# A change to a kernel

A Trainium2 kernel in raw Bass. Each change is traced through the code before it is run; then its result is given, and at the end why.

## The inputs

The reference program's inputs, by name, type and shape:

~~~text
r_bottom_output: float32 [2048, 128]
ids: int32 [2048, 26]
tbl_0: float32 [1250, 128]
tbl_1: float32 [12500, 128]
tbl_2: float32 [1250, 128]
tbl_3: float32 [12500, 128]
tbl_4: float32 [125000, 128]
tbl_5: float32 [1250, 128]
tbl_6: float32 [1000, 128]
tbl_7: float32 [1250, 128]
tbl_8: float32 [12500, 128]
tbl_9: float32 [1250, 128]
tbl_10: float32 [12500, 128]
tbl_11: float32 [12500, 128]
tbl_12: float32 [1250, 128]
tbl_13: float32 [12500, 128]
tbl_14: float32 [1000, 128]
tbl_15: float32 [12500, 128]
tbl_16: float32 [12500, 128]
tbl_17: float32 [1000, 128]
tbl_18: float32 [1250, 128]
tbl_19: float32 [1250, 128]
tbl_20: float32 [1000, 128]
tbl_21: float32 [1000, 128]
tbl_22: float32 [1250, 128]
tbl_23: float32 [1250, 128]
tbl_24: float32 [1250, 128]
tbl_25: float32 [1250, 128]
W_top1: float32 [479, 512]
b_top1: float32 [512]
W_top2: float32 [512, 256]
b_top2: float32 [256]
W_top3: float32 [256, 1]
~~~

## The kernel

This version passes the check below.

~~~python
import concourse.bass as bass
import numpy as np
from concourse import mybir
from contextlib import ExitStack
P = 128
BATCH = 2048
TILES = BATCH // P
D = 128
TABLES = 26
SLOTS = TABLES + 1
PAD = 32
NG = SLOTS - 1
HALF = SLOTS // 2
PAIRS = SLOTS * (SLOTS - 1) // 2
N1, N2 = 512, 256
C1 = N1 // P
PARTS = 2
ALWAYS = 16
SOMETIMES = 4
HOT = TABLES - ALWAYS
HOT_BASE = HOT - SOMETIMES
FOUR = 4
BLOCKS = P // PAD
TILE_COLUMNS = BLOCKS * (1 + ALWAYS // FOUR)
BOTTOM_SLOT = ALWAYS + SOMETIMES
ROWS = 128
RING = 5
XTILES = 4
WIDE = 2 * P
STAGES = 5
ONEHOTS = 3
BOTTOMS = 6
PIECE_MAX = 4
PAIR = 2
HALF_ROWS = PAIR * PAD
GROUPS_PER_BLOCK = PAD // 4
CHUNKS = [min(P, PAIRS - P * c) for c in range(-(-PAIRS // P))]
GROUPS = TILES // 2
HOTS = [HOT_BASE, HOT, HOT, HOT, HOT_BASE, HOT, HOT, HOT]
FIRST = [sum(HOTS[:n]) for n in range(GROUPS + 1)]
LOOKUPS = [(n, u) for n in range(GROUPS) for u in range(HOTS[n])]
UNITS = []
for _t in range(TILES):
    if HOTS[_t // 2] == HOT_BASE:
        UNITS.append((_t, None))
    UNITS += [(_t, _j) for _j in range(BLOCKS)]
UNITS_OF = {b: [n for n, (t, j) in enumerate(UNITS) if BLOCKS * t + (j or 0) == b] for b in range(TILES * BLOCKS)}
JOBS = [(2 * m, 2 * m + 1) for m in range(GROUPS - 1)] + [(TILES - 2,), (TILES - 1,)]
JOB_OF = {t: (g, tiles.index(t)) for g, tiles in enumerate(JOBS) for t in tiles}
def hot_slot(u):
    return BOTTOM_SLOT + 1 + u if u < HOT_BASE else ALWAYS + u - HOT_BASE
def pieces(chunks):
    count = -(-chunks // PIECE_MAX)
    return [-(-chunks * h // count) for h in range(count + 1)]
def pick(rows):
    order = sorted(range(TABLES), key=lambda f: (rows[f], f))
    return order[:HOT], sorted(order[HOT:])
def features(hot, gathered):
    return [1 + f for f in gathered + hot[HOT_BASE:]] + [0] + [1 + f for f in hot[:HOT_BASE]]
def pair_row(a, b):
    f, g = min(a, b), max(a, b)
    return f * SLOTS - f * (f + 1) // 2 + g - f - 1
def folded_pairs():
    out = []
    for e in range(HALF, HALF + PAIRS):
        r, c = e // NG, e % NG
        if c >= HALF - r:
            out.append((HALF - r, c + 1))
        else:
            out.append((HALF + r, HALF + 1 + r + c))
    return out
def build(nc, table, rows_in, hot_ids, hot_tables, bottom_t, w1, b1, w2, row_vecs, out):
    fp32, fp32r, i16, i32 = mybir.dt.float32, mybir.dt.float32r, mybir.dt.int16, mybir.dt.int32
    ALU = mybir.AluOpType
    ACT = mybir.ActivationFunctionType
    HC = [t.shape[1] // D for t in hot_tables]
    HC_MAX = max(HC)
    PIECE = [pieces(c) for c in HC]
    FIRST_PIECE = [sum(len(p) - 1 for p in PIECE[:u]) for u in range(HOT + 1)]
    PIECE_OF = [(u, h) for u in range(HOT) for h in range(len(PIECE[u]) - 1)]
    ASKED = [(i, u, h) for i, (n, u) in enumerate(LOOKUPS) for h in range(len(PIECE[u]) - 1)]
    ASKED_AT = {(i, h): p for p, (i, u, h) in enumerate(ASKED)}
    PRODUCTS = [[PARTS * sum(HC[:u]) for u in range(h + 1)] for h in HOTS]
    SLICES = BLOCKS * 2
    with ExitStack() as ctx:
        def sb(name, shape, dt=fp32):
            return ctx.enter_context(nc.sbuf_tensor(name, shape, dt))
        def ps(name, shape, dt=fp32):
            return ctx.enter_context(nc.psum_tensor(name, shape, dt))
        def sem(name):
            return ctx.enter_context(nc.semaphore(name))
        ident = sb("ident", [P, P])
        rows_sb = sb("rows_sb", [P, (TILES + 1) * TILE_COLUMNS], i32)
        idx = rows_sb[:, 0:TILES * TILE_COLUMNS]
        X = sb("X", [P, RING, BLOCKS, D])
        XT = sb("XT", [P, XTILES, P, PAD])
        ids_wide = sb("ids_wide", [ROWS, HOT, WIDE], i16)
        row_number = sb("row_number", [P, HC_MAX], i16)
        row_value = sb("row_value", [P, HC_MAX])
        stage_sb = sb("stage_sb", [ROWS, STAGES * PIECE_MAX * D])
        stage = [stage_sb[:, PIECE_MAX * D * s:PIECE_MAX * D * (s + 1)] for s in range(STAGES)]
        tab = [sb(f"tab{u}", [ROWS, PARTS, HC[u] * D], fp32r) for u in range(HOT)]
        onehot = [sb(f"onehot{s}", [ROWS, PIECE_MAX, WIDE], fp32r) for s in range(ONEHOTS)]
        bottomT = sb("bottomT", [P, BOTTOMS, P])
        gram_sb = sb("gram_sb", [P, NG, PAD])
        Z = sb("Z", [P, NG, PAD])
        folded = sb("folded", [P, HALF + 1, NG])
        fill_mask = sb("fill_mask", [P, HALF - 1, HALF - 1])
        w1_sb = sb("w1_sb", [P, len(CHUNKS) + 1, N1])
        w2_sb = sb("w2_sb", [P, C1, N2])
        b1_sb = sb("b1_sb", [P, C1])
        vec_sb = sb("vec_sb", [P, 2, N2])
        h1T = stage_sb[:, 0:C1 * 2 * P].rearrange("p (c s) -> p c s", c=C1)
        zt_at = [C1 * 2 * P + len(CHUNKS) * 2 * P * s for s in range(3)]
        ZT = [stage_sb[:, zt_at[s]:zt_at[s + 1]].rearrange("p (c t s) -> p c t s", t=2, s=P) for s in range(2)]
        h2 = sb("h2", [P, N2])
        y = sb("y", [P, TILES])
        xt_ps = [ps(f"xt_ps{b}", [P, 512]) for b in range(2)]
        gram_ps = ps("gram_ps", [P, 2, 512])
        hot_ps = [ps(f"hot_ps{b}", [P, 512]) for b in range(2)]
        zh_ps = ps("zh_ps", [P, 512])
        h1_ps = ps("h1_ps", [P, 512])
        rows_loaded = sem("rows_loaded")
        idx_ready = sem("idx_ready")
        gathered = [sem(f"gathered{g}") for g in range(RING)]
        ids_low_in = sem("ids_low_in")
        ids_high_in = sem("ids_high_in")
        stage_in = [sem(f"stage_in{s}") for s in range(STAGES)]
        bottom_in = [sem(f"bottom_in{s}") for s in range(BOTTOMS // 2)]
        w1_in = sem("w1_in")
        w2_in = sem("w2_in")
        b1_in = sem("b1_in")
        vecs_in = sem("vecs_in")
        ident_zero = sem("ident_zero")
        ident_ready = sem("ident_ready")
        mask_ones = sem("mask_ones")
        mask_ready = sem("mask_ready")
        rows_counted = sem("rows_counted")
        row_values = sem("row_values")
        pads_zero = sem("pads_zero")
        part0 = sem("part0")
        part1 = sem("part1")
        onehot_ready = sem("onehot_ready")
        piece_used = sem("piece_used")
        hot_full = sem("hot_full")
        hot_placed = sem("hot_placed")
        bottom_placed = sem("bottom_placed")
        xt_full = sem("xt_full")
        xt_moved = [sem(f"xt_moved{b}") for b in range(2)]
        gram_full = sem("gram_full")
        gram_kept = sem("gram_kept")
        z_ready = sem("z_ready")
        folded_high = sem("folded_high")
        folded_all = sem("folded_all")
        zt_full = sem("zt_full")
        zt_moved = sem("zt_moved")
        h1_full = sem("h1_full")
        h1_moved = sem("h1_moved")
        h2_full = sem("h2_full")
        h2_moved = sem("h2_moved")
        prod_done = sem("prod_done")
        y_out = sem("y_out")
        block = ctx.enter_context(nc.Block())
        def wait(eng, s, value):
            if value > 0:
                eng.wait_ge(s, value)
        def zt_bank(t):
            return zh_ps if t < TILES - 1 else xt_ps[0]
        def h1_bank(g, c):
            if g < len(JOBS) - 1:
                return h1_ps[:, 2 * P * (c % 2):2 * P * (c % 2) + P * len(JOBS[g])]
            return (h1_ps, xt_ps[1], hot_ps[0], hot_ps[1])[c][:, 0:P]
        def slice_of(b):
            n = b // SLICES + 1
            if n == GROUPS:
                return n, 0, 0
            return n, PRODUCTS[n][-1] * (b % SLICES) // SLICES, PRODUCTS[n][-1] * (b % SLICES + 1) // SLICES
        def ended(b):
            n, low, high = slice_of(b)
            return [FIRST[n] + u for u in range(HOTS[n % GROUPS]) if low < PRODUCTS[n % GROUPS][u + 1] <= high]
        def pieces_ended(b):
            n, low, high = slice_of(b)
            return [ASKED_AT[FIRST[n] + u, h] for u in range(HOTS[n % GROUPS]) for h in range(len(PIECE[u]) - 1)
                    if low < PRODUCTS[n % GROUPS][u] + PARTS * PIECE[u][h + 1] <= high]
        def is_last(p):
            i, u, h = ASKED[p]
            return h == len(PIECE[u]) - 2
        def wait_bottom(eng, t):
            eng.wait_ge(bottom_in[t // 2 % 3], 16 * (t // BOTTOMS + 1))
        @block.sync
        def _(sp):
            LOW = HOT // 2
            def load_low_ids(n):
                if n > 0:
                    sp.wait_ge(onehot_ready, ASKED_AT[FIRST[n - 1] + LOW, 0])
                sp.dma_start(ids_wide[:, 0:LOW, :], hot_ids[n:n + 1, 0:LOW, :].to_broadcast([ROWS, LOW, WIDE])
                             ).then_inc(ids_low_in, 16)
            def load_high_ids(n):
                wait(sp, onehot_ready, ASKED_AT[FIRST[n], 0])
                sp.dma_start(ids_wide[:, LOW:HOTS[n], :],
                             hot_ids[n:n + 1, LOW:HOTS[n], :].to_broadcast([ROWS, HOTS[n] - LOW, WIDE])
                             ).then_inc(ids_high_in, 16)
            def load_piece(q):
                u, h = PIECE_OF[q]
                begin, end = PIECE[u][h], PIECE[u][h + 1]
                wait(sp, part1, q - STAGES + 1)
                sp.dma_start(stage[q % STAGES][:, 0:D * (end - begin)], hot_tables[u][:, D * begin:D * end]
                             ).then_inc(stage_in[q % STAGES], 16)
            def load_bottom(k):
                slot = k % (BOTTOMS // 2)
                if k >= BOTTOMS // 2:
                    sp.wait_ge(h1_full, C1 * (k - BOTTOMS // 2 + 1))
                    sp.wait_ge(bottom_placed, 2 * (k - BOTTOMS // 2 + 1))
                sp.dma_start(bottomT[:, 2 * slot:2 * slot + 2, :], bottom_t[:, 2 * k:2 * k + 2, :]
                             ).then_inc(bottom_in[slot], 16)
            sp.dma_start(rows_sb[:], rows_in).then_inc(rows_loaded, 16)
            load_piece(0)
            load_low_ids(0)
            for q in range(1, STAGES):
                load_piece(q)
            load_high_ids(0)
            for q in range(STAGES, FIRST_PIECE[HOT_BASE]):
                load_piece(q)
            sp.dma_start(b1_sb[:], b1).then_inc(b1_in, 16)
            load_bottom(0)
            load_low_ids(1)
            for q in range(FIRST_PIECE[HOT_BASE], FIRST_PIECE[HOT_BASE + 1]):
                load_piece(q)
            load_high_ids(1)
            for q in range(FIRST_PIECE[HOT_BASE + 1], FIRST_PIECE[HOT]):
                load_piece(q)
            load_bottom(1)
            load_bottom(2)
            sp.dma_start(w1_sb[:], w1).then_inc(w1_in, 16)
            sp.dma_start(w2_sb[:], w2).then_inc(w2_in, 16)
            sp.dma_start(vec_sb[:], row_vecs.to_broadcast([P, 2, N2])).then_inc(vecs_in, 16)
            for n in range(2, GROUPS):
                load_low_ids(n)
                load_high_ids(n)
                if n >= BOTTOMS // 2:
                    load_bottom(n)
            sp.wait_ge(prod_done, TILES)
            sp.dma_start(out, y[:]).then_inc(y_out, 16)
            sp.wait_ge(y_out, 16)
        @block.gpsimd
        def _(pool):
            pool.memset(ident[:], 0.0).then_inc(ident_zero, 1)
            pool.wait_ge(ident_zero, 1)
            pool.affine_select(out=ident[:], in_=ident[:], compare_op=ALU.not_equal, fill=1.0, base=0,
                               pattern=[[-1, P]], channel_multiplier=1).then_inc(ident_ready, 1)
            pool.iota(row_number[:], pattern=[[ROWS, HC_MAX]], base=0, channel_multiplier=1
                      ).then_inc(rows_counted, 1)
            pool.memset(fill_mask[:], 1.0).then_inc(mask_ones, 1)
            pool.wait_ge(mask_ones, 1)
            pool.affine_select(out=fill_mask[:], in_=fill_mask[:], compare_op=ALU.is_ge, fill=0.0,
                               base=HALF - 2, pattern=[[-1, HALF - 1], [-1, HALF - 1]], channel_multiplier=0
                               ).then_inc(mask_ready, 1)
            pool.wait_ge(idx_ready, 1)
            for n, (t, j) in enumerate(UNITS):
                wait(pool, xt_full, n - RING + 1)
                for k in range(FOUR):
                    column = TILE_COLUMNS * t + (k if j is None else BLOCKS + FOUR * j + k)
                    pool.indirect_dma_start(X[:, n % RING, k, :], None, table,
                                            bass.IndirectOffsetOnAxis(idx[:, column:column + 1], 0)
                                            ).then_inc(gathered[n % RING], 16)
        @block.tensor
        def _(pe):
            def transposes(n):
                pe.wait_ge(gathered[n % RING], 16 * FOUR * (n // RING + 1))
                wait(pe, xt_moved[n % 2], n // 2)
                for k in range(FOUR):
                    mm = pe.transpose(xt_ps[n % 2][:, P * k:P * (k + 1)], X[:, n % RING, k, :], ident[:])
                mm.then_inc(xt_full, 1)
            def gram(b):
                t, j = b // BLOCKS, b % BLOCKS
                for n in UNITS_OF[b]:
                    pe.wait_ge(xt_moved[n % 2], n // 2 + 1)
                if j == 0:
                    pe.wait_ge(hot_placed, FIRST[t // 2 + 1])
                    pe.wait_ge(bottom_placed, t + 1)
                wait(pe, gram_kept, b - 1)
                for k in range(PAD // PAIR):
                    pos, rows, at = PAD * j + PAIR * k, HALF_ROWS * (k % 2), PAIR * NG * (k // 2)
                    pair = XT[:, t % XTILES, pos:pos + PAIR, :]
                    mm = pe.matmul(gram_ps[rows:rows + HALF_ROWS, b % 2, at:at + PAIR * NG],
                                   pair.rearrange("d s f -> d (s f)"), pair[:, :, 1:SLOTS], start=True, stop=True)
                mm.then_inc(gram_full, 1)
            def lookups(n, begin, end):
                for at in range(begin, end):
                    u = sum(1 for p in PRODUCTS[n][1:] if p <= at)
                    i = FIRST[n] + u
                    c, part = (at - PRODUCTS[n][u]) // PARTS, (at - PRODUCTS[n][u]) % PARTS
                    if at == PRODUCTS[n][u]:
                        wait(pe, hot_placed, i - 1)
                    h = sum(1 for begin in PIECE[u][1:] if begin <= c)
                    p = ASKED_AT[i, h]
                    if part == 0 and c == PIECE[u][h]:
                        if n < 2:
                            pe.wait_ge(part0, FIRST_PIECE[u] + h + 1)
                            pe.wait_ge(part1, FIRST_PIECE[u] + h + 1)
                        pe.wait_ge(onehot_ready, p + 1)
                    mm = pe.matmul(hot_ps[i % 2][:, 0:WIDE], tab[u][:, part, D * c:D * (c + 1)],
                                   onehot[p % ONEHOTS][:, c - PIECE[u][h], :],
                                   start=(c == 0 and part == 0), stop=(c == HC[u] - 1 and part == PARTS - 1))
                    if at + 1 == PRODUCTS[n][u + 1]:
                        mm.then_inc(hot_full, 1)
                    elif part == PARTS - 1 and c + 1 == PIECE[u][h + 1]:
                        mm.then_inc(piece_used, 1)
            def lookup_slice(b):
                n, low, high = slice_of(b)
                lookups(n, low, high)
            def z_transposes(t):
                pe.wait_ge(folded_all, t + 1)
                if t < TILES - 1:
                    wait(pe, zt_moved, t)
                    wait(pe, h2_moved, t - 1 if t % 2 == 1 else t - 2)
                else:
                    pe.wait_ge(xt_moved[0], (len(UNITS) + 1) // 2)
                pairs = folded[:].rearrange("p r c -> p (r c)")[:, HALF:HALF + PAIRS]
                for c, k in enumerate(CHUNKS):
                    mm = pe.transpose(zt_bank(t)[0:k, P * c:P * (c + 1)], pairs[:, P * c:P * c + k], ident[:])
                mm.then_inc(zt_full, 1)
            def layer1(g, c):
                tiles = JOBS[g]
                count = len(tiles)
                if c == 0:
                    if g == 0:
                        pe.wait_ge(w1_in, 16)
                    pe.wait_ge(zt_moved, tiles[-1] + 1)
                    wait_bottom(pe, tiles[0])
                if g == len(JOBS) - 1:
                    pe.wait_ge(h1_moved, C1 * g)
                    pe.wait_ge(xt_moved[1], len(UNITS) // 2)
                    pe.wait_ge(hot_placed, len(LOOKUPS))
                elif c % 2 == 0:
                    wait(pe, h1_moved, C1 * g + c)
                bottom = tiles[0] % BOTTOMS
                pe.matmul(h1_bank(g, c), w1_sb[:, len(CHUNKS), P * c:P * (c + 1)],
                          bottomT[:, bottom:bottom + count, :], start=True, stop=False)
                for j, k in enumerate(CHUNKS):
                    mm = pe.matmul(h1_bank(g, c), w1_sb[0:k, j, P * c:P * (c + 1)],
                                   ZT[g % 2][0:k, j, 0:count, :], start=False, stop=(j == len(CHUNKS) - 1))
                mm.then_inc(h1_full, 1)
            def layer2(t):
                g = JOB_OF[t][0]
                if t == 0:
                    pe.wait_ge(w2_in, 16)
                wait(pe, h2_moved, t)
                pe.wait_ge(zt_moved, min(2 * (t // 2) + 3, TILES - 1))
                for c in range(C1):
                    pe.wait_ge(h1_moved, C1 * g + c + 1)
                    mm = pe.matmul(zh_ps[:, 0:N2], h1T[:, c, P * (t % 2):P * (t % 2 + 1)], w2_sb[:, c, :],
                                   start=(c == 0), stop=(c == C1 - 1))
                mm.then_inc(h2_full, 1)
            def mlp(t, j):
                g = t // 2 - 1
                if j == 1 and t > 0:
                    z_transposes(t - 1)
                if t == TILES - 1 and j >= 2:
                    layer1(len(JOBS) - 2, 2 * (j - 2))
                    layer1(len(JOBS) - 2, 2 * (j - 2) + 1)
                if g >= 0:
                    if t % 2 == 0 and j >= 2:
                        layer1(g, j - 2)
                    if t % 2 == 1 and j < 2:
                        layer1(g, j + 2)
                    if t % 2 == 1 and j >= 2:
                        layer2(2 * g + j - 2)
            def step(b):
                for n in UNITS_OF.get(b + 1, []):
                    transposes(n)
                lookup_slice(b)
                gram(b)
                mlp(b // BLOCKS, b % BLOCKS)
            pe.wait_ge(ident_ready, 1)
            pe.wait_ge(pads_zero, 2)
            for u in range(HOT_BASE):
                lookups(0, PRODUCTS[0][u], PRODUCTS[0][u + 1])
                if u == 3:
                    for n in UNITS_OF[0]:
                        transposes(n)
            for b in range(TILES * BLOCKS):
                step(b)
            z_transposes(TILES - 1)
            layer2(TILES - 2)
            for c in range(C1):
                layer1(len(JOBS) - 1, c)
            layer2(TILES - 1)
        def move_xt(eng, copy, n):
            t, j = UNITS[n]
            b = n % 2
            eng.wait_ge(xt_full, n + 1)
            if j is None:
                wait(eng, gram_full, BLOCKS * (t - XTILES + 1))
                copy(XT[:, t % XTILES, :, ALWAYS:ALWAYS + SOMETIMES],
                     xt_ps[b][:].rearrange("d (s f) -> d s f", f=FOUR)).then_inc(xt_moved[b], 1)
            else:
                wait(eng, gram_full, BLOCKS * (t - XTILES) + j + 1)
                copy(XT[:, t % XTILES, PAD * j:PAD * (j + 1), 0:ALWAYS].rearrange("d s (k f) -> d s k f", f=FOUR),
                     xt_ps[b][:].rearrange("d (k s f) -> d s k f", s=PAD, f=FOUR)).then_inc(xt_moved[b], 1)
        def keep_gram(eng, copy, b, quadrants):
            t, j = b // BLOCKS, b % BLOCKS
            eng.wait_ge(gram_full, b + 1)
            wait(eng, z_ready, t)
            for q in quadrants:
                rows = slice(PAD * q, PAD * (q + 1))
                mine = slice(NG * (q % PAIR), NG * (q % PAIR + 1))
                kept = copy(gram_sb[rows, :, GROUPS_PER_BLOCK * j:GROUPS_PER_BLOCK * (j + 1)].rearrange("p n g -> p g n"),
                            gram_ps[rows, b % 2, 0:GROUPS_PER_BLOCK * PAIR * NG
                                    ].rearrange("p (g n) -> p g n", n=PAIR * NG)[:, :, mine])
            kept.then_inc(gram_kept, 1)
        @block.vector
        def _(dve):
            def moves(b):
                for n in UNITS_OF.get(b, []):
                    if n % 2 == 1:
                        move_xt(dve, nc.vector.tensor_copy, n)
            def one_hot(p):
                if p >= len(ASKED):
                    return
                i, u, h = ASKED[p]
                n = LOOKUPS[i][0]
                if u == 0 and h == 0:
                    dve.wait_ge(ids_low_in, 16 * (n + 1))
                if u == HOT // 2 and h == 0:
                    dve.wait_ge(ids_high_in, 16 * (n + 1))
                before = p - ONEHOTS
                if before >= 0 and is_last(before):
                    dve.wait_ge(hot_full, ASKED[before][0] + 1)
                elif before >= 0:
                    dve.wait_ge(piece_used, sum(1 for k in range(before + 1) if not is_last(k)))
                for c in range(PIECE[u][h], PIECE[u][h + 1]):
                    compared = dve.tensor_scalar(onehot[p % ONEHOTS][:, c - PIECE[u][h], :], ids_wide[:, u, :],
                                                 row_value[:, c:c + 1], None, ALU.is_equal)
                compared.then_inc(onehot_ready, 1)
            def z_transpose(t):
                dve.wait_ge(gram_kept, BLOCKS * (t + 1) + (1 if t == TILES - 1 else 0))
                wait(dve, folded_all, t)
                dve.transpose(Z[:].rearrange("p n m -> p (n m)"), gram_sb[:].rearrange("p n g -> p (n g)")
                              ).then_inc(z_ready, 1)
            def fold(t):
                dve.wait_ge(z_ready, t + 1)
                wait(dve, zt_full, t)
                dve.tensor_copy(folded[:], Z[:, :, HALF::-1].rearrange("p g f -> p f g")).then_inc(folded_high, 1)
                dve.wait_ge(folded_high, t + 1)
                first = PAD * (HALF - 1) + HALF + 1 + PAD + 1
                low = Z[:].rearrange("p g f -> p (g f)")[:, first:first + (PAD + 1) * (HALF - 1)]
                dve.copy_predicated(folded[:, 1:HALF, 0:HALF - 1], fill_mask[:].bitcast(i32),
                                    low.rearrange("p (r c) -> p r c", c=PAD + 1)[:, :, 0:HALF - 1]
                                    ).then_inc(folded_all, 1)
            def move_zt(t):
                g, at = JOB_OF[t]
                dve.wait_ge(zt_full, t + 1)
                wait(dve, h1_full, C1 * (g - 1))
                dve.tensor_copy(ZT[g % 2][:, :, at, :],
                                zt_bank(t)[:, 0:len(CHUNKS) * P].rearrange("p (c s) -> p c s", s=P)).then_inc(zt_moved, 1)
            def layer3(t):
                if t == 0:
                    dve.wait_ge(vecs_in, 16)
                dve.wait_ge(h2_full, t + 1)
                wait(dve, prod_done, t)
                dve.tensor_tensor(h2[:], zh_ps[:, 0:N2], vec_sb[:, 0, :], ALU.add).then_inc(h2_moved, 1)
                dve.wait_ge(h2_moved, t + 1)
                dve.scalar_tensor_tensor(h2[:], h2[:], 0.0, vec_sb[:, 1, :], ALU.max, ALU.mult,
                                         accum_out=y[:, t:t + 1]).then_inc(prod_done, 1)
            def split_second(q):
                u, h = PIECE_OF[q]
                at = slice(D * PIECE[u][h], D * PIECE[u][h + 1])
                dve.wait_ge(part0, q + 1)
                dve.tensor_tensor(tab[u][:, 1, at], stage[q % STAGES][:, 0:at.stop - at.start], tab[u][:, 0, at],
                                  ALU.subtract).then_inc(part1, 1)
            def step(b):
                t, j = b // BLOCKS, b % BLOCKS
                if j == 0 and t > 0:
                    z_transpose(t - 1)
                if j == 2 and t > 0:
                    move_zt(t - 1)
                moves(b + 1)
                for p in pieces_ended(b):
                    one_hot(p + ONEHOTS)
                if j == 0 and t > 0:
                    fold(t - 1)
                if b < SOMETIMES:
                    u = HOT_BASE + b
                    for q in range(FIRST_PIECE[u], FIRST_PIECE[u + 1]):
                        split_second(q)
                if t >= 3 and t % 2 == 1 and j == 3:
                    layer3(t - 3)
                if t >= 4 and t % 2 == 0 and j == 0:
                    layer3(t - 3)
            dve.wait_ge(rows_loaded, 16)
            chunks = idx.rearrange("p (t c) -> p t c", t=TILES)
            starts = rows_sb[:, TILES * TILE_COLUMNS:].rearrange("p (t c) -> p t c", t=1)
            dve.tensor_tensor(chunks, chunks, starts.to_broadcast([P, TILES, TILE_COLUMNS]), ALU.add
                              ).then_inc(idx_ready, 1)
            dve.memset(XT[:, :, :, SLOTS:PAD], 0.0).then_inc(pads_zero, 1)
            dve.memset(zh_ps[:], 0.0).then_inc(pads_zero, 1)
            dve.wait_ge(rows_counted, 1)
            dve.tensor_copy(row_value[:], row_number[:]).then_inc(row_values, 1)
            dve.wait_ge(row_values, 1)
            for q in range(FIRST_PIECE[HOT_BASE]):
                split_second(q)
                one_hot(q)
            dve.wait_ge(mask_ready, 1)
            moves(0)
            for p in range(FIRST_PIECE[HOT_BASE], FIRST_PIECE[HOT_BASE] + ONEHOTS):
                one_hot(p)
            for b in range(TILES * BLOCKS):
                step(b)
            keep_gram(dve, nc.vector.tensor_copy, TILES * BLOCKS - 1, (2, 3))
            z_transpose(TILES - 1)
            fold(TILES - 1)
            layer3(TILES - 3)
            move_zt(TILES - 1)
            layer3(TILES - 2)
            layer3(TILES - 1)
        @block.scalar
        def _(act):
            def moves(b):
                for n in UNITS_OF.get(b, []):
                    if n % 2 == 0:
                        move_xt(act, nc.scalar.copy, n)
            def place_hot(i):
                n, u = LOOKUPS[i]
                at = 2 * n % XTILES
                act.wait_ge(hot_full, i + 1)
                wait(act, gram_full, 2 * BLOCKS * (n - 1))
                act.copy(XT[:, at:at + 2, :, hot_slot(u)], hot_ps[i % 2][:, 0:WIDE].rearrange("d (t s) -> d t s", t=2)
                         ).then_inc(hot_placed, 1)
            def place_bottom(t):
                if t == TILES:
                    return
                wait(act, gram_full, BLOCKS * (t - XTILES + 1))
                wait_bottom(act, t)
                act.copy(XT[:, t % XTILES, :, BOTTOM_SLOT].rearrange("d (g q) -> d g q", q=4),
                         bottomT[:, t % BOTTOMS, :].rearrange("d (q g) -> d g q", q=4)).then_inc(bottom_placed, 1)
            def relu(g, c):
                tiles = JOBS[g]
                act.wait_ge(h1_full, C1 * g + (c + 1 if g == len(JOBS) - 1 else c - c % 2 + 2))
                if c == 0:
                    wait(act, h2_full, tiles[0] if len(tiles) == 2 else tiles[0] - 1)
                if g == 0 and c == 0:
                    act.wait_ge(part1, FIRST_PIECE[HOT])
                at = P * (tiles[0] % 2)
                act.activation(h1T[:, c, at:at + P * len(tiles)], h1_bank(g, c), ACT.Relu,
                               bias=b1_sb[:, c:c + 1]).then_inc(h1_moved, 1)
            def split_first(q):
                u, h = PIECE_OF[q]
                at = slice(D * PIECE[u][h], D * PIECE[u][h + 1])
                act.wait_ge(stage_in[q % STAGES], 16 * (q // STAGES + 1))
                act.copy(tab[u][:, 0, at], stage[q % STAGES][:, 0:at.stop - at.start]).then_inc(part0, 1)
            def relus(t, j):
                g = t // 2 - 1
                if g >= 0 and t % 2 == 1 and j == 0:
                    relu(g, 0)
                    relu(g, 1)
                if g >= 0 and t % 2 == 1 and j == 2:
                    relu(g, 2)
                    relu(g, 3)
            def step(b):
                t, j = b // BLOCKS, b % BLOCKS
                relus(t, j)
                moves(b + 1)
                for i in ended(b):
                    place_hot(i)
                if j == 2:
                    place_bottom(t + 1)
                if b < SOMETIMES:
                    u = HOT_BASE + b
                    for q in range(FIRST_PIECE[u], FIRST_PIECE[u + 1]):
                        split_first(q)
                keep_gram(act, nc.scalar.copy, b, (0, 1) if b == TILES * BLOCKS - 1 else (0, 1, 2, 3))
                if t == TILES - 1 and j >= 2:
                    relu(len(JOBS) - 2, 2 * (j - 2))
                    relu(len(JOBS) - 2, 2 * (j - 2) + 1)
            for u in range(HOT_BASE):
                for q in range(FIRST_PIECE[u], FIRST_PIECE[u + 1]):
                    split_first(q)
                if u > 0:
                    place_hot(u - 1)
            moves(0)
            place_hot(HOT_BASE - 1)
            act.wait_ge(b1_in, 16)
            place_bottom(0)
            for b in range(TILES * BLOCKS):
                step(b)
            for c in range(C1):
                relu(len(JOBS) - 1, c)
def kernel(**inputs):
    import numpy as _np
    import concourse.bacc as _bacc
    from concourse import mybir as _mybir
    from concourse.bass_utils import run_bass_kernel_spmd as _run
    tables = [_np.asarray(inputs[f"tbl_{f}"]) for f in range(TABLES)]
    hot, rest = pick([t.shape[0] for t in tables])
    ids = _np.asarray(inputs["ids"])
    pos = _np.arange(P)
    lane = PAD * (pos % 4) + pos // 4
    sample = lane[None, :] * TILES + _np.arange(TILES)[:, None]
    listed = rest + hot[HOT_BASE:]
    starts = _np.cumsum([0] + [tables[f].shape[0] for f in listed])[:-1].astype(_np.int32)
    wanted = ids[sample][:, :, listed].reshape(TILES, BLOCKS, PAD, TILE_COLUMNS // BLOCKS, FOUR)
    always = wanted[:, :, :, :-1].transpose(2, 4, 0, 1, 3).reshape(P, TILES, ALWAYS)
    extra = wanted[:, :, :, -1].transpose(2, 3, 0, 1).reshape(P, TILES, BLOCKS)
    columns = _np.concatenate([extra, always], axis=2).reshape(P, TILES * TILE_COLUMNS)
    lists = starts.reshape(TILE_COLUMNS // BLOCKS, FOUR).T
    lists = _np.concatenate([_np.repeat(lists[:, -1:], BLOCKS, axis=1), _np.tile(lists[:, :-1], (1, BLOCKS))], axis=1)
    starts = _np.tile(lists, (PAD, 1))
    hot_ids = ids[sample][:, :, hot].reshape(GROUPS, WIDE, HOT).transpose(0, 2, 1).astype(_np.int16)
    feature = features(hot, rest)
    pairs = [pair_row(feature[a], feature[b]) for a, b in folded_pairs()]
    order = pairs + [0] * (P * len(CHUNKS) - PAIRS) + [PAIRS + d for d in range(D)]
    w1 = _np.asarray(inputs["W_top1"])[order].reshape(len(CHUNKS) + 1, P, N1).transpose(1, 0, 2)
    host = {
        "table": _np.concatenate([tables[f] for f in listed], axis=0),
        "rows": _np.concatenate([columns, starts], axis=1),
        "hot_ids": hot_ids,
        "bottom_t": _np.asarray(inputs["r_bottom_output"]).reshape(P, TILES, D).transpose(2, 1, 0),
        "w1": w1,
        "b1": _np.asarray(inputs["b_top1"]).reshape(C1, P).T,
        "w2": _np.asarray(inputs["W_top2"]).reshape(C1, P, N2).transpose(1, 0, 2),
        "vecs": _np.stack([_np.asarray(inputs["b_top2"]), _np.asarray(inputs["W_top3"])[:, 0]])[None],
    }
    for u, f in enumerate(hot):
        padded = _np.pad(tables[f], ((0, -tables[f].shape[0] % ROWS), (0, 0)))
        host[f"hot{u}"] = padded.reshape(-1, ROWS, D).transpose(1, 0, 2).reshape(ROWS, -1)
    nc = _bacc.Bacc("TRN2", target_bir_lowering=False, num_devices=1, dynamic_dma_scratch_size=4096)
    arrays, dram = {}, {}
    for name, a in host.items():
        a = _np.ascontiguousarray(a)
        arrays[f"in_{name}_dram"] = a
        dram[name] = nc.dram_tensor(f"in_{name}_dram", a.shape, _mybir.dt.from_np(a.dtype), kind="ExternalInput").ap()
    out = nc.dram_tensor("out_0_dram", (P, TILES), _mybir.dt.float32, kind="ExternalOutput").ap()
    build(nc, dram["table"], dram["rows"], dram["hot_ids"], [dram[f"hot{u}"] for u in range(HOT)],
          dram["bottom_t"], dram["w1"], dram["b1"], dram["w2"], dram["vecs"], out)
    r = _run(nc, [arrays], core_ids=[0])
    return _np.asarray(r.results[0]["out_0_dram"]).reshape(BATCH, 1)
~~~

## The check

Each version is built for the chip and then run in the instruction-level simulator with its race detector on. The run must end, and the outputs must be finite and agree with the reference within bounds. A version can fail by a data race, a semaphore race, a deadlock, NaN or inf, wrong values, a read of memory that it has not written, or a refusal by the build. The simulator fills memory that was never written with NaN and refuses most reads of bytes that still belong to an earlier tile.

## Change 1, to the kernel above

~~~diff
--- before.py
+++ after.py
@@ -24,16 +24,15 @@
 TILE_COLUMNS = BLOCKS * (1 + ALWAYS // FOUR)
 BOTTOM_SLOT = ALWAYS + SOMETIMES
 ROWS = 128
-RING = 5
+RING = 7
 XTILES = 4
 WIDE = 2 * P
 STAGES = 5
-ONEHOTS = 3
+ONEHOTS = 5
 BOTTOMS = 6
 PIECE_MAX = 4
-PAIR = 2
-HALF_ROWS = PAIR * PAD
-GROUPS_PER_BLOCK = PAD // 4
+RUNS = 2
+GROUPS_PER_BANK = 16
 CHUNKS = [min(P, PAIRS - P * c) for c in range(-(-PAIRS // P))]
 GROUPS = TILES // 2
 HOTS = [HOT_BASE, HOT, HOT, HOT, HOT_BASE, HOT, HOT, HOT]
@@ -81,7 +80,7 @@
     ASKED = [(i, u, h) for i, (n, u) in enumerate(LOOKUPS) for h in range(len(PIECE[u]) - 1)]
     ASKED_AT = {(i, h): p for p, (i, u, h) in enumerate(ASKED)}
     PRODUCTS = [[PARTS * sum(HC[:u]) for u in range(h + 1)] for h in HOTS]
-    SLICES = BLOCKS * 2
+    SLICES = RUNS * BLOCKS * 2
     with ExitStack() as ctx:
         def sb(name, shape, dt=fp32):
             return ctx.enter_context(nc.sbuf_tensor(name, shape, dt))
@@ -93,7 +92,7 @@
         rows_sb = sb("rows_sb", [P, (TILES + 1) * TILE_COLUMNS], i32)
         idx = rows_sb[:, 0:TILES * TILE_COLUMNS]
         X = sb("X", [P, RING, BLOCKS, D])
-        XT = sb("XT", [P, XTILES, P, PAD])
+        XT = sb("XT", [P, XTILES, P, SLOTS])
         ids_wide = sb("ids_wide", [ROWS, HOT, WIDE], i16)
         row_number = sb("row_number", [P, HC_MAX], i16)
         row_value = sb("row_value", [P, HC_MAX])
@@ -102,7 +101,6 @@
         tab = [sb(f"tab{u}", [ROWS, PARTS, HC[u] * D], fp32r) for u in range(HOT)]
         onehot = [sb(f"onehot{s}", [ROWS, PIECE_MAX, WIDE], fp32r) for s in range(ONEHOTS)]
         bottomT = sb("bottomT", [P, BOTTOMS, P])
-        gram_sb = sb("gram_sb", [P, NG, PAD])
         Z = sb("Z", [P, NG, PAD])
         folded = sb("folded", [P, HALF + 1, NG])
         fill_mask = sb("fill_mask", [P, HALF - 1, HALF - 1])
@@ -115,10 +113,11 @@
         ZT = [stage_sb[:, zt_at[s]:zt_at[s + 1]].rearrange("p (c t s) -> p c t s", t=2, s=P) for s in range(2)]
         h2 = sb("h2", [P, N2])
         y = sb("y", [P, TILES])
-        xt_ps = [ps(f"xt_ps{b}", [P, 512]) for b in range(2)]
+        xt_ps = ps("xt_ps", [P, 512])
         gram_ps = ps("gram_ps", [P, 2, 512])
         hot_ps = [ps(f"hot_ps{b}", [P, 512]) for b in range(2)]
-        zh_ps = ps("zh_ps", [P, 512])
+        zt_ps = ps("zt_ps", [P, 512])
+        h2_ps = ps("h2_ps", [P, 512])
         h1_ps = ps("h1_ps", [P, 512])
         rows_loaded = sem("rows_loaded")
         idx_ready = sem("idx_ready")
@@ -146,9 +145,8 @@
         hot_placed = sem("hot_placed")
         bottom_placed = sem("bottom_placed")
         xt_full = sem("xt_full")
-        xt_moved = [sem(f"xt_moved{b}") for b in range(2)]
+        xt_moved = sem("xt_moved")
         gram_full = sem("gram_full")
-        gram_kept = sem("gram_kept")
         z_ready = sem("z_ready")
         folded_high = sem("folded_high")
         folded_all = sem("folded_all")
@@ -164,17 +162,16 @@
         def wait(eng, s, value):
             if value > 0:
                 eng.wait_ge(s, value)
-        def zt_bank(t):
-            return zh_ps if t < TILES - 1 else xt_ps[0]
         def h1_bank(g, c):
             if g < len(JOBS) - 1:
                 return h1_ps[:, 2 * P * (c % 2):2 * P * (c % 2) + P * len(JOBS[g])]
-            return (h1_ps, xt_ps[1], hot_ps[0], hot_ps[1])[c][:, 0:P]
-        def slice_of(b):
-            n = b // SLICES + 1
+            return (h1_ps, xt_ps, hot_ps[0], hot_ps[1])[c][:, 0:P]
+        def slice_of(b, begin=0, end=RUNS):
+            n = b // (2 * BLOCKS) + 1
             if n == GROUPS:
                 return n, 0, 0
-            return n, PRODUCTS[n][-1] * (b % SLICES) // SLICES, PRODUCTS[n][-1] * (b % SLICES + 1) // SLICES
+            at = RUNS * (b % (2 * BLOCKS))
+            return n, PRODUCTS[n][-1] * (at + begin) // SLICES, PRODUCTS[n][-1] * (at + end) // SLICES
         def ended(b):
             n, low, high = slice_of(b)
             return [FIRST[n] + u for u in range(HOTS[n % GROUPS]) if low < PRODUCTS[n % GROUPS][u + 1] <= high]
@@ -267,24 +264,27 @@
         def _(pe):
             def transposes(n):
                 pe.wait_ge(gathered[n % RING], 16 * FOUR * (n // RING + 1))
-                wait(pe, xt_moved[n % 2], n // 2)
+                wait(pe, xt_moved, n)
                 for k in range(FOUR):
-                    mm = pe.transpose(xt_ps[n % 2][:, P * k:P * (k + 1)], X[:, n % RING, k, :], ident[:])
+                    mm = pe.transpose(xt_ps[:, P * k:P * (k + 1)], X[:, n % RING, k, :], ident[:])
                 mm.then_inc(xt_full, 1)
-            def gram(b):
+            def gram(b, run):
                 t, j = b // BLOCKS, b % BLOCKS
-                for n in UNITS_OF[b]:
-                    pe.wait_ge(xt_moved[n % 2], n // 2 + 1)
-                if j == 0:
-                    pe.wait_ge(hot_placed, FIRST[t // 2 + 1])
-                    pe.wait_ge(bottom_placed, t + 1)
-                wait(pe, gram_kept, b - 1)
-                for k in range(PAD // PAIR):
-                    pos, rows, at = PAD * j + PAIR * k, HALF_ROWS * (k % 2), PAIR * NG * (k // 2)
-                    pair = XT[:, t % XTILES, pos:pos + PAIR, :]
-                    mm = pe.matmul(gram_ps[rows:rows + HALF_ROWS, b % 2, at:at + PAIR * NG],
-                                   pair.rearrange("d s f -> d (s f)"), pair[:, :, 1:SLOTS], start=True, stop=True)
-                mm.then_inc(gram_full, 1)
+                if run == 0:
+                    pe.wait_ge(xt_moved, UNITS_OF[b][-1] + 1)
+                    if j == 0:
+                        pe.wait_ge(hot_placed, FIRST[t // 2 + 1])
+                        pe.wait_ge(bottom_placed, t + 1)
+                        wait(pe, z_ready, t)
+                count = PAD // RUNS
+                for pos in range(PAD * j + count * run, PAD * j + count * (run + 1)):
+                    group, q = pos // 4, pos % 4
+                    at = NG * (group % GROUPS_PER_BANK)
+                    sample = XT[:, t % XTILES, pos, :]
+                    mm = pe.matmul(gram_ps[PAD * q:PAD * q + SLOTS, group // GROUPS_PER_BANK, at:at + NG],
+                                   sample, sample[:, 1:SLOTS], start=True, stop=True)
+                if run == RUNS - 1:
+                    mm.then_inc(gram_full, 1)
             def lookups(n, begin, end):
                 for at in range(begin, end):
                     u = sum(1 for p in PRODUCTS[n][1:] if p <= at)
@@ -306,19 +306,15 @@
                         mm.then_inc(hot_full, 1)
                     elif part == PARTS - 1 and c + 1 == PIECE[u][h + 1]:
                         mm.then_inc(piece_used, 1)
-            def lookup_slice(b):
-                n, low, high = slice_of(b)
+            def lookup_run(b, run):
+                n, low, high = slice_of(b, run, run + 1)
                 lookups(n, low, high)
             def z_transposes(t):
                 pe.wait_ge(folded_all, t + 1)
-                if t < TILES - 1:
-                    wait(pe, zt_moved, t)
-                    wait(pe, h2_moved, t - 1 if t % 2 == 1 else t - 2)
-                else:
-                    pe.wait_ge(xt_moved[0], (len(UNITS) + 1) // 2)
+                wait(pe, zt_moved, t)
                 pairs = folded[:].rearrange("p r c -> p (r c)")[:, HALF:HALF + PAIRS]
                 for c, k in enumerate(CHUNKS):
-                    mm = pe.transpose(zt_bank(t)[0:k, P * c:P * (c + 1)], pairs[:, P * c:P * c + k], ident[:])
+                    mm = pe.transpose(zt_ps[0:k, P * c:P * (c + 1)], pairs[:, P * c:P * c + k], ident[:])
                 mm.then_inc(zt_full, 1)
             def layer1(g, c):
                 tiles = JOBS[g]
@@ -330,7 +326,7 @@
                     wait_bottom(pe, tiles[0])
                 if g == len(JOBS) - 1:
                     pe.wait_ge(h1_moved, C1 * g)
-                    pe.wait_ge(xt_moved[1], len(UNITS) // 2)
+                    pe.wait_ge(xt_moved, len(UNITS))
                     pe.wait_ge(hot_placed, len(LOOKUPS))
                 elif c % 2 == 0:
                     wait(pe, h1_moved, C1 * g + c)
@@ -346,10 +342,9 @@
                 if t == 0:
                     pe.wait_ge(w2_in, 16)
                 wait(pe, h2_moved, t)
-                pe.wait_ge(zt_moved, min(2 * (t // 2) + 3, TILES - 1))
                 for c in range(C1):
                     pe.wait_ge(h1_moved, C1 * g + c + 1)
-                    mm = pe.matmul(zh_ps[:, 0:N2], h1T[:, c, P * (t % 2):P * (t % 2 + 1)], w2_sb[:, c, :],
+                    mm = pe.matmul(h2_ps[:, 0:N2], h1T[:, c, P * (t % 2):P * (t % 2 + 1)], w2_sb[:, c, :],
                                    start=(c == 0), stop=(c == C1 - 1))
                 mm.then_inc(h2_full, 1)
             def mlp(t, j):
@@ -367,18 +362,22 @@
                     if t % 2 == 1 and j >= 2:
                         layer2(2 * g + j - 2)
             def step(b):
-                for n in UNITS_OF.get(b + 1, []):
+                for n in UNITS_OF.get(b + 1, [])[:-1]:
                     transposes(n)
-                lookup_slice(b)
-                gram(b)
+                lookup_run(b, 0)
+                for n in UNITS_OF.get(b + 1, [])[-1:]:
+                    transposes(n)
+                gram(b, 0)
+                for run in range(1, RUNS):
+                    lookup_run(b, run)
+                    gram(b, run)
                 mlp(b // BLOCKS, b % BLOCKS)
             pe.wait_ge(ident_ready, 1)
             pe.wait_ge(pads_zero, 2)
             for u in range(HOT_BASE):
                 lookups(0, PRODUCTS[0][u], PRODUCTS[0][u + 1])
-                if u == 3:
-                    for n in UNITS_OF[0]:
-                        transposes(n)
+                if u >= 3 and u - 3 in UNITS_OF[0]:
+                    transposes(u - 3)
             for b in range(TILES * BLOCKS):
                 step(b)
             z_transposes(TILES - 1)
@@ -388,33 +387,17 @@
             layer2(TILES - 1)
         def move_xt(eng, copy, n):
             t, j = UNITS[n]
-            b = n % 2
             eng.wait_ge(xt_full, n + 1)
             if j is None:
                 wait(eng, gram_full, BLOCKS * (t - XTILES + 1))
                 copy(XT[:, t % XTILES, :, ALWAYS:ALWAYS + SOMETIMES],
-                     xt_ps[b][:].rearrange("d (s f) -> d s f", f=FOUR)).then_inc(xt_moved[b], 1)
+                     xt_ps[:].rearrange("d (s f) -> d s f", f=FOUR)).then_inc(xt_moved, 1)
             else:
                 wait(eng, gram_full, BLOCKS * (t - XTILES) + j + 1)
                 copy(XT[:, t % XTILES, PAD * j:PAD * (j + 1), 0:ALWAYS].rearrange("d s (k f) -> d s k f", f=FOUR),
-                     xt_ps[b][:].rearrange("d (k s f) -> d s k f", s=PAD, f=FOUR)).then_inc(xt_moved[b], 1)
-        def keep_gram(eng, copy, b, quadrants):
-            t, j = b // BLOCKS, b % BLOCKS
-            eng.wait_ge(gram_full, b + 1)
-            wait(eng, z_ready, t)
-            for q in quadrants:
-                rows = slice(PAD * q, PAD * (q + 1))
-                mine = slice(NG * (q % PAIR), NG * (q % PAIR + 1))
-                kept = copy(gram_sb[rows, :, GROUPS_PER_BLOCK * j:GROUPS_PER_BLOCK * (j + 1)].rearrange("p n g -> p g n"),
-                            gram_ps[rows, b % 2, 0:GROUPS_PER_BLOCK * PAIR * NG
-                                    ].rearrange("p (g n) -> p g n", n=PAIR * NG)[:, :, mine])
-            kept.then_inc(gram_kept, 1)
+                     xt_ps[:].rearrange("d (k s f) -> d s k f", s=PAD, f=FOUR)).then_inc(xt_moved, 1)
         @block.vector
         def _(dve):
-            def moves(b):
-                for n in UNITS_OF.get(b, []):
-                    if n % 2 == 1:
-                        move_xt(dve, nc.vector.tensor_copy, n)
             def one_hot(p):
                 if p >= len(ASKED):
                     return
@@ -434,9 +417,10 @@
                                                  row_value[:, c:c + 1], None, ALU.is_equal)
                 compared.then_inc(onehot_ready, 1)
             def z_transpose(t):
-                dve.wait_ge(gram_kept, BLOCKS * (t + 1) + (1 if t == TILES - 1 else 0))
+                dve.wait_ge(gram_full, BLOCKS * (t + 1))
                 wait(dve, folded_all, t)
-                dve.transpose(Z[:].rearrange("p n m -> p (n m)"), gram_sb[:].rearrange("p n g -> p (n g)")
+                dve.transpose(Z[:].rearrange("p g (b m) -> p g b m", b=2),
+                              gram_ps[:, :, 0:NG * GROUPS_PER_BANK].rearrange("p b (m g) -> p g b m", g=NG)
                               ).then_inc(z_ready, 1)
             def fold(t):
                 dve.wait_ge(z_ready, t + 1)
@@ -453,13 +437,13 @@
                 dve.wait_ge(zt_full, t + 1)
                 wait(dve, h1_full, C1 * (g - 1))
                 dve.tensor_copy(ZT[g % 2][:, :, at, :],
-                                zt_bank(t)[:, 0:len(CHUNKS) * P].rearrange("p (c s) -> p c s", s=P)).then_inc(zt_moved, 1)
+                                zt_ps[:, 0:len(CHUNKS) * P].rearrange("p (c s) -> p c s", s=P)).then_inc(zt_moved, 1)
             def layer3(t):
                 if t == 0:
                     dve.wait_ge(vecs_in, 16)
                 dve.wait_ge(h2_full, t + 1)
                 wait(dve, prod_done, t)
-                dve.tensor_tensor(h2[:], zh_ps[:, 0:N2], vec_sb[:, 0, :], ALU.add).then_inc(h2_moved, 1)
+                dve.tensor_tensor(h2[:], h2_ps[:, 0:N2], vec_sb[:, 0, :], ALU.add).then_inc(h2_moved, 1)
                 dve.wait_ge(h2_moved, t + 1)
                 dve.scalar_tensor_tensor(h2[:], h2[:], 0.0, vec_sb[:, 1, :], ALU.max, ALU.mult,
                                          accum_out=y[:, t:t + 1]).then_inc(prod_done, 1)
@@ -475,7 +459,6 @@
                     z_transpose(t - 1)
                 if j == 2 and t > 0:
                     move_zt(t - 1)
-                moves(b + 1)
                 for p in pieces_ended(b):
                     one_hot(p + ONEHOTS)
                 if j == 0 and t > 0:
@@ -493,8 +476,8 @@
             starts = rows_sb[:, TILES * TILE_COLUMNS:].rearrange("p (t c) -> p t c", t=1)
             dve.tensor_tensor(chunks, chunks, starts.to_broadcast([P, TILES, TILE_COLUMNS]), ALU.add
                               ).then_inc(idx_ready, 1)
-            dve.memset(XT[:, :, :, SLOTS:PAD], 0.0).then_inc(pads_zero, 1)
-            dve.memset(zh_ps[:], 0.0).then_inc(pads_zero, 1)
+            dve.memset(gram_ps[:], 0.0).then_inc(pads_zero, 1)
+            dve.memset(zt_ps[:], 0.0).then_inc(pads_zero, 1)
             dve.wait_ge(rows_counted, 1)
             dve.tensor_copy(row_value[:], row_number[:]).then_inc(row_values, 1)
             dve.wait_ge(row_values, 1)
@@ -502,12 +485,10 @@
                 split_second(q)
                 one_hot(q)
             dve.wait_ge(mask_ready, 1)
-            moves(0)
             for p in range(FIRST_PIECE[HOT_BASE], FIRST_PIECE[HOT_BASE] + ONEHOTS):
                 one_hot(p)
             for b in range(TILES * BLOCKS):
                 step(b)
-            keep_gram(dve, nc.vector.tensor_copy, TILES * BLOCKS - 1, (2, 3))
             z_transpose(TILES - 1)
             fold(TILES - 1)
             layer3(TILES - 3)
@@ -518,8 +499,7 @@
         def _(act):
             def moves(b):
                 for n in UNITS_OF.get(b, []):
-                    if n % 2 == 0:
-                        move_xt(act, nc.scalar.copy, n)
+                    move_xt(act, nc.scalar.copy, n)
             def place_hot(i):
                 n, u = LOOKUPS[i]
                 at = 2 * n % XTILES
@@ -569,7 +549,6 @@
                     u = HOT_BASE + b
                     for q in range(FIRST_PIECE[u], FIRST_PIECE[u + 1]):
                         split_first(q)
-                keep_gram(act, nc.scalar.copy, b, (0, 1) if b == TILES * BLOCKS - 1 else (0, 1, 2, 3))
                 if t == TILES - 1 and j >= 2:
                     relu(len(JOBS) - 2, 2 * (j - 2))
                     relu(len(JOBS) - 2, 2 * (j - 2) + 1)
@@ -578,7 +557,8 @@
                     split_first(q)
                 if u > 0:
                     place_hot(u - 1)
-            moves(0)
+                if u >= 4 and u - 4 in UNITS_OF[0]:
+                    move_xt(act, nc.scalar.copy, u - 4)
             place_hot(HOT_BASE - 1)
             act.wait_ge(b1_in, 16)
             place_bottom(0)
~~~

### Trace

1. Hunks in order.
- Constants: `RING` 5→7, `ONEHOTS` 3→5, new `RUNS = 2`, `GROUPS_PER_BANK = 16`; `SLICES` 8→16.
- SBUF: `XT` loses its pad slots (32→27) and `gram_sb` goes. PSUM: one `xt_ps`; `zh_ps` becomes `zt_ps` and `h2_ps`.
- Semaphores: one `xt_moved`; `gram_kept` removed. `slice_of` takes a run range.
- PE: single-bank transposes, one-sample gram matmuls in two runs, lookups in two runs, fewer waits in `z_transposes` and `layer2`, new start order.
- DVE: no moves; `z_transpose` reads `gram_ps`; memsets of `gram_ps` and `zt_ps`.
- ACT: all moves, no `keep_gram`.

2. Space. PSUM banks: `xt_ps` 1, `gram_ps` 2, `hot_ps` 2, `zt_ps`, `h2_ps`, `h1_ps`: 8, the full count. SBUF per partition: `XT` −4·128·5·4 = −10240, `gram_sb` −3328, `X` +2·4·128·4 = +4096, `onehot` +2·4096 = +8192. Net −1280, so it fits.

3. Gram geometry. For pos 0..127, q = pos%4 and group = pos//4 in 0..31. Group 15 ends at column 416; group 16 starts bank 1. Rows are 32q..32q+26, starting at 0/32/64/96, one column tile each. Operands are `XT[:, slot, pos, :]` (27 columns) and slots 1..26. Each matmul has `start=True, stop=True`, so clearing bits elsewhere in bank × quadrant disturbs no open sum; the Trainium skill's PSUM page says data stays.

4. Do the new columns reach `Z` in the old layout? Previously pos = 32j+2k+s gave row block 2(k%2)+s = pos%4 and g = 8j+k//2 = pos//4. Now `"p b (m g) -> p g b m"` with g=26 gives, for each feature, 2×16 = 32 groups in group order. 26 blocks of 32×32 in each quadrant fill `Z`. The input has three free dims (steps 1, 512, 26), and the fp32 output matches its 26×2×16 shape. It spans two banks; the skill's advanced page allows reading multiple PSUM banks in one instruction. There is one PSUM input.

5. Rows 27..31 of each quadrant are read but no matmul writes them. `dve.memset(gram_ps[:], 0.0)` wrote them; PE starts after `pe.wait_ge(pads_zero, 2)`. `zt_ps` rows 95..127 of the last chunk (351−256 = 95) are read by `move_zt` and come from its memset, now for tile 15 too.

6. `XT` without pads: slots 0..15 from j-units, 20 from `place_bottom`, 21..26 from hot u<6, 16..19 from the None unit or u=6..9. All are waited for by `hot_placed`, `bottom_placed` and `xt_moved`. `UNITS_OF[b][-1] + 1` is valid for one counter since units are in order and ACT alone increments it.

7. Is `gram_ps`, now one tile deep, overwritten early? `gram(4t,0)` waits `z_ready >= t`; `z_transpose(t-1)` waits `gram_full >= 4t`. For t=1: PE waits 1, DVE waits 4, supplied by blocks 0..3. For t=15: 15 and 60. DVE must finish step 4t−1 first; its `layer3` needs `h2_full` from mlp(t−1,2), already issued. No cycle. The final transpose waits 64.

8. Other banks. `xt_ps`: `wait(pe, xt_moved, n)` requires units 0..n−1 moved. Job 8 reuses it after `xt_moved >= len(UNITS)`. `zt_ps`: `wait(pe, zt_moved, t)`. `h2_ps`: `wait(pe, h2_moved, t)`, the read by `layer3`. The removed cross waits existed because both users shared `zh_ps`; they now have separate banks. `layer1` still waits for its own `zt_moved`.

9. Start-up. `UNITS_OF[0]` is [0, 1]. PE: lookup 3, transposes(0), lookup 4, transposes(1) waiting `xt_moved >= 1`, lookup 5. ACT: at u=4, splits, `place_hot(3)`, move 0; at u=5, splits, `place_hot(4)`, move 1. PE is past lookup 4 when it waits for move 0, and that move needs u=4 pieces, lookup 3 and transposes(0), none of them behind that wait. Lookup 5 waits `hot_placed >= 4`, done before move 0. DVE `one_hot(q)` waits for piece q−5, which is looser than before. Closed.

10. One-hot depth. `before = p - ONEHOTS` and `one_hot(p + ONEHOTS)` agree. The prefill after the start covers piece indices 0..4 of group 1; index 4 belongs to u≤4, so only low ids are needed. SP provides them before the u=6 pieces. Does `load_low_ids(n)` overwrite early? It waits until all low one-hots of n−1 are made. High ids wait for the whole earlier group.

11. Ring of seven: `wait(pool, xt_full, n - 6)` confirms unit n−7 transposed. For n=7 it waits 1. `gathered[n % 7]` reaches 64·(n//7+1), full multiples for four DMAs, with one unit in flight per semaphore. Closed.

12. The last transpose of b+1 now follows `lookup_run(b, 0)`, while ACT runs `moves(b + 1)` before `place_hot` for `ended(b)`. Can the run need a placement ACT has not reached? Starting lookup i waits `hot_placed >= i-1`, meaning i−2 placed. Trouble needs the end of i−2, all of i−1 and the start of i within one run of T/16 products. Ten equal eight-chunk tables give T=160, 10 per run against 16 products per lookup: safe. Ten tables mostly of one chunk (T near 26) give at most 2 products per run: also safe. Mixed tiny and large tables would stall. The row counts are not worked out here, so this stays a conditional risk.

13. Two-unit boundary, b+1=32: transposes of the None unit precede run 0 and those of (8,0) follow it, after ACT moves the former. ACT is in step 31 by then; its earlier waits concern PE steps up to 30. `gram_full >= 20` is met for the None unit and 17 for the other.

14. Run slices: the runs of b cover floor(T·2b/16) to floor(T·(2b+2)/16), the same as T·b/8 to T·(b+1)/8. `ended` and `pieces_ended` use the full range, so counts agree. `gram_full` is incremented only on the last run; TensorE matmuls complete in program order per the Trainium skill's TensorE page.

15. Tail. ACT in step 62 runs relu(7,0), waiting `h2_full >= 13`; PE mlp(15,2) issues both layer1 parts, then layer2(12). `layer1(7,2)` waits `h1_moved >= 30`, supplied there. Then `z_transposes(15)` waits `folded_all` 16 and `zt_moved` 15, both supplied by DVE before `layer3(13)`. No cycle.

16. Weighing. The riskiest new access is the DVE transpose straight from `gram_ps`; `dve.wait_ge(gram_full, BLOCKS * (t + 1))`, `wait(pe, z_ready, t)` and the memset close it. The remaining doubt is the table-size-dependent cycle of step 12, plus acceptance of the four-dimensional transpose. The forecast is a pass.

Verdict before the run: it passes the check (chance of passing: 80 in 100).

### Result

The version passed the check. It also gave the right result on a Trainium2 chip.

## Why change 1 passed

A near version deadlocked:

~~~text
DeadlockException: Deadlock detected!
simulate(): machine quiescent with 29 timeline(s) still parked — deadlock:
  core 0 I-1143: parked on SemWait { wait: SyncWait { sync_type: semaphore, id: 138, ant_name: Some("xt_moved"), wait_mode: sem_ge_imm, wait_value: Some(1), wait_reg: None }, receive_overhead_ns: 29 }
  core 0 I-264: parked on SemWait { wait: SyncWait { sync_type: semaphore, id: 137, ant_name: Some("xt_full"), wait_mode: sem_ge_imm, wait_value: Some(2), wait_reg: None }, receive_overhead_ns: 8 }
[cut]
~~~

From that version to this one:

~~~diff
--- before.py
+++ after.py
@@ -282,6 +282,6 @@
                     at = NG * (group % GROUPS_PER_BANK)
                     sample = XT[:, t % XTILES, pos, :]
-                    mm = pe.matmul(gram_ps[PAD * q:PAD * q + NG, group // GROUPS_PER_BANK, at:at + NG],
-                                   sample[:, 0:NG], sample[:, 1:SLOTS], start=True, stop=True)
+                    mm = pe.matmul(gram_ps[PAD * q:PAD * q + SLOTS, group // GROUPS_PER_BANK, at:at + NG],
+                                   sample, sample[:, 1:SLOTS], start=True, stop=True)
                 if run == RUNS - 1:
                     mm.then_inc(gram_full, 1)
@@ -377,7 +377,6 @@
             for u in range(HOT_BASE):
                 lookups(0, PRODUCTS[0][u], PRODUCTS[0][u + 1])
-                if u == 3:
-                    for n in UNITS_OF[0]:
-                        transposes(n)
+                if u >= 3 and u - 3 in UNITS_OF[0]:
+                    transposes(u - 3)
             for b in range(TILES * BLOCKS):
                 step(b)
@@ -559,5 +558,6 @@
                 if u > 0:
                     place_hot(u - 1)
-            moves(0)
+                if u >= 4 and u - 4 in UNITS_OF[0]:
+                    move_xt(act, nc.scalar.copy, u - 4)
             place_hot(HOT_BASE - 1)
             act.wait_ge(b1_in, 16)
~~~

The easiest place to break is start-up, where both first units share the single bank `xt_ps`. Unit 1's transposes wait on `wait(pe, xt_moved, n)`, so ACT must move unit 0 first.

In the near version PE issues both units after lookup 3, while ACT calls `moves(0)` only after its `HOT_BASE` loop. Before that, at u=5, ACT runs `place_hot(4)`, which waits `hot_full >= 5`. Lookup 4 supplies that count, and PE issues it after unit 1's transposes. PE waits for ACT and ACT waits for PE.

I-1143, parked on `xt_moved` for 1, is likely PE at unit 1. I-264, parked on `xt_full` for 2, is likely Pool at n=8: `wait(pool, xt_full, n - RING + 1)` gives 2. It is a victim. ACT's `hot_full` wait is not in the printed part of the message.

`if u >= 3 and u - 3 in UNITS_OF[0]` puts unit 1 after lookup 4, and `if u >= 4 and u - 4 in UNITS_OF[0]` makes ACT move unit 0 right after `place_hot(3)`, which needs only lookup 3. The deciding rule comes from the code: each queue passes its waits in order, so a wait may not precede the work that feeds its supplier. The message confirms the stall. The kernel before the change had two banks and `xt_moved` semaphores, so neither first unit waited for a move.

The trace in hindsight. The forecast was right. Step 9 decided it: it walks lookups 3, 4 and 5 against `place_hot(3)`, move 0, `place_hot(4)` and move 1, and finds no cycle. Step 12 is false where it says "Mixed tiny and large tables would stall": a stall needs the end of lookup i−2, all of i−1 and the start of i inside one first run, which only some mixes give. The step rests on row counts that it does not work out. The pass settles that the checked tables do not meet that condition, and that the four-dimensional transpose from `gram_ps` is accepted and right, on the chip too. Other table sizes are not run.

To carry over. When two PSUM banks with their own semaphores become one, walk the prologue of producer and evacuating engine together: the second fill's wait must need only a move that its engine reaches without work queued behind that fill.
